# A change to a kernel

A Trainium2 kernel in raw Bass. Each change is traced through the code before it is run; then its result is given, and at the end why.

## The inputs

From the reference program:

~~~python
kernel_name = 'mk_decoder_preln_d1_seqx_r8_c47a27'
~~~

The reference program's inputs, by name, type and shape:

~~~text
x: float32 [4, 256, 256]
ctx_512: float32 [4, 1601, 64]
L0_attn_w_qkv: float32 [768, 256]
L0_attn_b_qkv: float32 [768]
L0_attn_w_out: float32 [256, 256]
L0_attn_b_out: float32 [256]
L0_xattn_Wq: float32 [2048, 256]
L0_xattn_w_kc_q: float32 [16, 128, 192]
L0_xattn_w_kc_kv: float32 [16, 128, 64]
L0_xattn_W_qr: float32 [16, 192, 64]
L0_xattn_W_kr: float32 [16, 64, 64]
L0_xattn_Wo: float32 [256, 2048]
L0_ffn_gate_w: float32 [16, 256]
L0_ffn_w_gate_up: float32 [16, 256, 352]
L0_ffn_w_down: float32 [16, 176, 256]
L0_ffn_shared_gate_up: float32 [256, 704]
L0_ffn_shared_down: float32 [352, 256]
~~~

## The kernel

This version passes the check below. Parts that the changes do not touch are left out, as marked.

~~~python
from contextlib import ExitStack
import numpy as np
import concourse.bass as bass
from concourse import mybir
from concourse.alu_op_type import AluOpType as ALU
B, S, D = 4, 256, 256
L, DC = 1601, 64
H, HK, DQ, R = 16, 128, 192, 64
E, I = 16, 176
P = 128
T = B * S
TT = T // P
KD = D // P
KT = -(-L // P)
LAST = L - (KT - 1) * P
UNITS = 4
G = B * UNITS
C = 4 * S
QT = C // P
CW = 402
NCHUNK = QT * 2
# ... lines 22 to 26 left out
def build(nc, x, ctxk, rope, wqkv, bqk, bvo, wout, wq, wkcq, wqr, wkr, wkckv, wo, gate, ffw, consts, out):
    f32, f32r = mybir.dt.float32, mybir.dt.float32r
    ACT, AX = mybir.ActivationFunctionType, mybir.AxisListType
    es = ExitStack()
    with es:
        def sb(name, shape, dt=f32):
            return es.enter_context(nc.sbuf_tensor(name, shape, dt))
        def sem(name):
            return es.enter_context(nc.semaphore(name))
        x_sb = sb("x_sb", [P, TT, D])
        hT = sb("hT", [P, KD, T])
        A_sb = sb("A_sb", [P, KD, UNITS * 256])
        Bo_sb = sb("Bo_sb", [P, 8, D])
        ident = sb("ident", [P, P])
        rank = sb("rank", [P, TT, E])
        ones64 = sb("ones64", [P, 64])
# ... lines 43 to 49 stand in the diff
        smx = sb("smx", [P, 2, 4, 2])
        big = sb("big", [P, 25088])
        def part(lo, hi, rows=P, **dims):
            a = big[0:rows, lo:hi]
            return a.rearrange("p (a n) -> p a n", **dims) if dims else a
        wq_sb = part(0, 4096, a=H)
        wkcq_sb = part(4096, 7168, a=H)
        qkT = part(7168, 11264, a=4)
        wo_sb = part(7168, 11264, a=H)
        wqkv_sb = part(11264, 12800, a=KD)
        wout_sb = part(12800, 13312, a=KD)
        v_sb = part(13312, 15360, a=TT)
# ... lines 62 to 72 stand in the diff
        accP = big[:, 14336:15360]
        nctx = big[:, 15360:15872]
        est = big[:, 15872:16384]
        corr = big[:, 16384:16896]
# ... lines 77 to 79 left out
        kvn = sb("kvn", [P, 2, KT, DC])
        mxp = sb("mxp", [P, QT, 2])
        mx = sb("mx", [P, QT])
        mrow = sb("mrow", [QT, 2, 2, P], f32r)
        arr = sb("arr", [P, 11264], f32r)
        Q1 = arr[:, 0:2048].rearrange("p (s n) -> p s n", s=2)
        Q2 = arr[:, 2048:4096].rearrange("p (s n) -> p s n", s=2)
        kcat = arr[:, 4096:7424].rearrange("p (s n) -> p s n", s=2)
        khs = arr[:, 7424:10752].rearrange("p (s n) -> p s n", s=2)
# ... lines 89 to 96 left out
        glo = arr[:, 10784:10816]
        wring = big[:, 8192:8192 + 3 * FW].rearrange("p (s n) -> p s n", s=3)
        silu = big[:, 12288:13312].rearrange("p (s n) -> p s n", s=2)
        hsu = big[:, 13312:14336].rearrange("p (s n) -> p s n", s=2)
# ... lines 101 to 107 stand in the diff
            eng.wait_ge(loads[name], 16)
        names = ["x0", "x1", "consts", "wqkv", "bias", "wout", "wkr", "wkckv", "wqr", "gate", "rope"]
        names += [f"wkcq{i}" for i in range(4)] + [f"wq{i}" for i in range(4)] + [f"wo{i}" for i in range(4)]
        for n in names:
# ... lines 112 to 140 stand in the diff
        s_evac = {"act": sem("s_evac_act"), "dve": sem("s_evac_dve")}
        def evacuated(eng, j):
            eng.wait_ge(s_evac[evac_by[j[0]]], done[j])
        s_link = sem("s_link")
# ... lines 145 to 148 left out
        s_smax = sem("s_smax")
        s_probs = sem("s_probs")
        s_const = sem("s_const")
# ... lines 152 to 155 left out
        s_khi = sem("s_khi")
        s_klo = sem("s_klo")
        s_qp = sem("s_qp")
        s_qhi = sem("s_qhi")
        s_qlo = sem("s_qlo")
        s_mch = sem("s_mch")
        s_mrd = sem("s_mrd")
        s_mx = sem("s_mx")
        s_mt = sem("s_mt")
        s_mrow = sem("s_mrow")
        s_mq = sem("s_mq")
        s_sc = sem("s_sc")
        s_exp = sem("s_exp")
        s_pv = sem("s_pv")
        s_addD = sem("s_addD")
        s_addP = sem("s_addP")
        s_acc = sem("s_acc")
        s_ctx = sem("s_ctx")
        s_sum = sem("s_sum")
# ... lines 175 to 179 left out
        s_l3 = sem("s_l3")
# ... lines 181 to 210 left out
        def kgroup(i):
            return range(4 * i, min(4 * i + 4, KT))
# ... lines 213 to 218 left out
        def _(sp):
# ... lines 220 to 241 left out
            sp.wait_ge(s_bank, filled[("S", B - 1)])
# ... lines 243 to 245 left out
            for g in range(-1, G - 1):
                if g >= 0 and g % UNITS == 0 and g // UNITS + 1 < B:
                    sp.wait_ge(s_kraw, g // UNITS + 1)
                    sp.dma_start(kraw[:, :, :], ctxk[g // UNITS + 1]).then_inc(ld_ctx, 16)
                n = g + 1
                sp.wait_ge(s_mrow, n + 1)
                if n >= 2:
                    sp.wait_ge(s_sc, 2 * KT * (n - 1))
                for half in range(2):
                    sp.dma_start(Q2[64 + half:65 + half, n % 2, :].rearrange("o (t q) -> o t q", t=QT).bitcast(f32),
                                 mrow[:, n % 2, half, :].bitcast(f32)).then_inc(s_mq, 16)
            for c in range(NF):
                if c == 0:
                    sp.wait_ge(s_pv, KT * G)
                    sp.wait_ge(s_acc, G)
# ... lines 261 to 264 left out
            for i in range(4):
                sp.wait_ge(s_fin, i + 1)
                sp.dma_start(out[:, 2 * i:2 * i + 2, :], x_sb[:, 2 * i:2 * i + 2, :]).then_inc(s_out, 16)
            sp.wait_ge(s_out, 64)
        @block.tensor
# ... lines 270 to 285 stand in the diff
                if kind in ("LT1", "LT2"):
                    k, half = i % 2, i // 2
                    if j == ("LT1", 0):
# ... lines 289 to 295 stand in the diff
                        arrived(pe, "wqkv")
                    evacuated(pe, ("LT1", 2 * half + 1))
                    for k in range(KD):
                        last = mm(ps[:, bk, :], wqkv_sb[:, k, m * P:(m + 1) * P], hT[:, k, half * 512:half * 512 + 512],
# ... lines 300 to 313 left out
                elif kind == "T":
                    pe.wait_ge(s_probs, i + 1)
# ... lines 316 to 334 left out
                elif kind == "D":
                    if i % 4 == 0:
                        arrived(pe, f"wkcq{i // 4}")
                        arrived(pe, f"wq{i // 4}")
                    for b in range(2):
                        last = mm(ps[0:96, bk, b * D:(b + 1) * D], wkcq_sb[:, i, 96 * b:96 * b + 96], wq_sb[:, i, :],
                                  start=True, stop=True)
# ... lines 342 to 360 stand in the diff
                        arrived(pe, "wkckv")
                    arrived(pe, f"wo{i}")
                    for t in range(2):
                        for r in range(2):
                            hh = 4 * i + 2 * r + t
                            last = mm(ps[64 * r:64 * r + 64, bk, t * D:(t + 1) * D], wkckv_sb[:, hh, :], wo_sb[:, hh, :],
                                      start=True, stop=True)
                elif kind == "K":
                    if i == 0:
                        pe.wait_ge(s_rope, 1)
                    last = key_transposes(bk, 0, i)
# ... lines 372 to 448 stand in the diff
                        if g + 1 < G and slot in SLOTS[CHUNKS[kt]]:
                            max_chunk(g + 1, chunks_beside(kt)[SLOTS[CHUNKS[kt]].index(slot)])
                    scores(g, kt, between)
                    if kt == KT - 1 and g + 2 < G:
# ... lines 453 to 466 left out
                    if g + 1 < G and kt == 11:
                        if g:
                            pe.wait_ge(s_rec, g)
                        if g % UNITS == 2 and g // UNITS + 1 < B:
                            pe.wait_ge(s_klo, 4 * (g // UNITS + 1))
# ... lines 472 to 474 left out
            for i in range(4):
                pe.wait_ge(s_norm, UNITS * (i + 1))
                if i == 0:
                    pe.wait_ge(s_exp, 2 * KT * G)
                    pe.wait_ge(s_ctx, G)
                    pe.wait_ge(s_rec, G)
                for t2 in range(2):
                    for p8 in range(8):
                        u, t = divmod(p8, 2)
                        last = mm(ps[:, i, t2 * D:(t2 + 1) * D], ctxn[:, UNITS * i + u, t * S + t2 * P:t * S + (t2 + 1) * P],
                                  Bo_sb[:, p8, :], start=p8 == 0, stop=p8 == 7)
                last.then_inc(s_o2, 1)
            for i in range(4):
# ... lines 488 to 494 stand in the diff
            pe.wait_ge(s_gs, 2)
            pe.wait_ge(s_x2, 4)
            for t in range(TT):
                terms = [(a, w, k) for k in range(KD) for a, w in ((xhi, ghi), (xlo, ghi), (xhi, glo))]
# ... lines 499 to 502 left out
            def up(n):
# ... lines 504 to 510 left out
                for gu in range(2):
# ... lines 512 to 514 left out
                    for m, (w, a, k) in enumerate(terms):
                        at = (k * 2 + gu) * P
# ... lines 517 to 524 left out
                mm(ps[:, 6, :], whi[0:64, c % 2, FW - P:FW], cT[:, tok], start=True, stop=True).then_inc(s_u, 1)
            def down(n):
# ... lines 527 to 529 left out
                at = 2 * KD * P
# ... lines 531 to 549 left out
        def _(act):
            acts = nc.scalar.activation
            chain = [0]
            nc.scalar.preload_act_table_set("natural_log_exp_and_others")
            def link(ins):
                chain[0] += 1
                ins.then_inc(s_alink, 1)
                act.wait_ge(s_alink, chain[0])
            def ln_estimate(n):
# ... lines 559 to 608 stand in the diff
                    act.wait_ge(s_pv, n - 3)
                    g4, kt4 = divmod(n - 4, KT)
                    if kt4 % 2 == 0:
                        act.wait_ge(s_addD, 6 * g4 + releasedD(kt4))
                    else:
                        act.wait_ge(s_addP, 5 * g4 + releasedP(kt4))
                for half in range(2):
                    act.wait_ge(s_sc, 2 * n + half + 1)
                    acts(probs[0:m, n % 4, half * 512:half * 512 + 512], ps[0:m, half, :], ACT.Exp).then_inc(s_exp, 1)
            def query_high(g):
                act.wait_ge(s_qp, g + 1)
                if g >= 2:
                    act.wait_ge(s_sc, 2 * KT * (g - 1))
                for r in range(2):
                    for dup in range(2):
                        last = acts(Q1[64 * dup:64 * dup + 64, g % 2, 512 * r:512 * r + 512], ps[64 * r:64 * r + 64, 4, :], ACT.Copy)
                last.then_inc(s_qhi, 1)
            def key_high(b, i):
                act.wait_ge(s_ktr, 4 * (b - 1) + i + 1)
                if i == 0 and b >= 2:
                    act.wait_ge(s_sc, 2 * KT * UNITS * (b - 1))
                w = len(kgroup(i)) * P
                at = slice(4 * P * i, 4 * P * i + w)
                acts(kcat[0:64, b % 2, at], ps[0:64, 3, 0:w], ACT.Copy).then_inc(s_khi, 1)
                acts(khs[0:64, b % 2, at], ps[0:64, 3, 0:w], ACT.Copy).then_inc(s_khi, 1)
            def read_context(g):
                act.wait_ge(s_pv, KT * (g + 1))
                if g:
                    act.wait_ge(s_norm, g)
                acts(nctx, ps[:, 2, :], ACT.Copy, scale=-1.0).then_inc(s_ctx, 1)
            def estimate(g):
                act.wait_ge(s_sum, g + 1)
                if g:
# ... lines 642 to 649 stand in the diff
                    if kt == 0 and g:
                        read_context(g - 1)
                    if kt == 3 and g:
                        estimate(g - 1)
# ... lines 654 to 661 left out
            for i in range(4):
                k, half = i % 2, i // 2
                act.wait_ge(s_l3, i + 1)
                acts(xhi[:, k, half * 512:half * 512 + 512], ps[:, 4 + i, :], ACT.Copy).then_inc(s_xhi, 1)
            act.wait_ge(s_rsub, 1)
            acts(rt[:, 1, :, :], rt[:, 0, :, :], ACT.Exp).then_inc(s_rexp, 1)
            def weights_high(c):
# ... lines 669 to 671 left out
                acts(whi[:, c % 2, :], wring[:, c % 3, :], ACT.Copy).then_inc(s_whi, 1)
# ... lines 673 to 676 left out
            acts(cT[0:E + 1, :].rearrange("p (b n) -> p b n", b=2), ps[0:E + 1, 6:8, :], ACT.Copy).then_inc(s_cthi, 1)
# ... lines 678 to 689 left out
        def _(pool):
            chain = [0]
            def link(ins):
                chain[0] += 1
                ins.then_inc(s_plink, 1)
                pool.wait_ge(s_plink, chain[0])
# ... lines 696 to 700 left out
            def rotate(b):
# ... lines 702 to 710 left out
                ins = nc.gpsimd.tensor_tensor(kt2[:, :, hd:DC], kraw[:, :, 0:hd], kcos[:, 1, :, hd:DC], ALU.mult)
# ... lines 712 to 737 left out
            for c in range(NF):
                pool.wait_ge(ld_ffw[c % 3], 16 * (c // 3 + 1))
                pool.wait_ge(s_whi, c + 1)
                nc.gpsimd.tensor_tensor(wlo[:, c % 2, 0:FW - P], wring[:, c % 3, 0:FW - P],
                                        whi[:, c % 2, 0:FW - P].bitcast(f32), ALU.subtract).then_inc(s_wlo, 1)
        @block.vector
        def _(dve):
            V = nc.vector
            chain = [0]
            def link(ins):
                chain[0] += 1
                ins.then_inc(s_link, 1)
                dve.wait_ge(s_link, chain[0])
            def layer_norm(n, half):
                for t in range(4):
                    ins = V.bn_stats(stats[:, t, :], x_sb[:, 4 * half + t, :])
                link(ins)
                for t in range(4):
                    ins = V.bn_aggr(mv[:, t, :], stats[:, t, :])
                link(ins)
                V.tensor_scalar(lnw[:, 0, :], mv[:, :, 1], EPS, None, ALU.add).then_inc(s_ln_var, 1)
                dve.wait_ge(s_ln_est, n + 1)
                link(V.tensor_tensor(lnw[:, 3, :], lnw[:, 2, :], lnw[:, 2, :], ALU.mult))
# ... lines 761 to 827 stand in the diff
                    dve.wait_ge(s_const, 1)
                for r in range(2):
                    last = V.tensor_tensor(Q2[0:64, g % 2, 512 * r:512 * r + 512], ps[64 * r:64 * r + 64, 4, :],
                                           Q1[0:64, g % 2, 512 * r:512 * r + 512].bitcast(f32), ALU.subtract)
                last.then_inc(s_qlo, 1)
            def key_low(b, i):
                dve.wait_ge(s_khi, 8 * b + 2 * (i + 1))
                w = len(kgroup(i)) * P
                at = slice(4 * P * i, 4 * P * i + w)
                V.tensor_tensor(kcat[64:128, b % 2, at], ps[0:64, 3, 0:w], kcat[0:64, b % 2, at].bitcast(f32),
                                ALU.subtract).then_inc(s_klo, 1)
            def max_chunk(g, i):
                dve.wait_ge(s_mch, NCHUNK * g + i + 1)
                if i == 0 and g:
                    dve.wait_ge(s_mx, g)
                t, half = divmod(i, 2)
                V.reduce_max(mxp[:, t, half:half + 1], ps[:, 4 + 2 * half:6 + 2 * half, 0:CW], AX.XY).then_inc(s_mrd, 1)
            def reduce_chunks(g):
                dve.wait_ge(s_mrd, NCHUNK * (g + 1))
                if g:
                    dve.wait_ge(s_mt, g)
                V.reduce_max(mx[:, :], mxp[:, :, :], AX.X).then_inc(s_mx, 1)
            def max_rows(g):
                dve.wait_ge(s_mt, g + 1)
                if g >= 2:
                    dve.wait_ge(s_mq, 32 * (g - 1))
                link(V.tensor_scalar(mrow[:, g % 2, 0, :], ps[0:QT, 3, 0:P], -1.0, None, ALU.mult))
                V.scalar_tensor_tensor(out=mrow[:, g % 2, 1, :], in0=ps[0:QT, 3, 0:P], scalar=-1.0,
                                       in1=mrow[:, g % 2, 0, :].bitcast(f32), op0=ALU.mult, op1=ALU.subtract).then_inc(s_mrow, 1)
            def add_even(g, kt):
# ... lines 858 to 860 left out
                dve.wait_ge(s_exp, 2 * n + 2)
                a = accD[:, g % 2, :]
                if kt == 2:
                    if g >= 2:
                        dve.wait_ge(s_sum, g - 1)
                    V.tensor_tensor(a, probs[:, (n - 2) % 4, :], probs[:, n % 4, :], ALU.add).then_inc(s_addD, 1)
                else:
                    dve.wait_ge(s_addD, 6 * g + releasedD(kt) - 1)
                    V.tensor_tensor(a[0:m], a[0:m], probs[0:m, n % 4, :], ALU.add).then_inc(s_addD, 1)
            def combine(g):
# ... lines 871 to 873 left out
                V.tensor_tensor(a, a, accP, ALU.add).then_inc(s_acc, 1)
            def reciprocal_sum(g):
                dve.wait_ge(s_est, g + 1)
                if g:
# ... lines 878 to 889 stand in the diff
                        combine(g - 1)
                    if kt == 4 and g:
                        reciprocal_sum(g - 1)
                    todo = list(chunks_beside(kt)) if g + 1 < G else []
# ... lines 894 to 910 left out
            dve.wait_ge(s_sc, 2 * KT * G)
            V.tensor_copy(ghi, gate_sb[:, :]).then_inc(s_gs, 1)
            dve.wait_ge(s_gs, 1)
            V.tensor_tensor(glo, gate_sb[:, :], ghi.bitcast(f32), ALU.subtract).then_inc(s_gs, 1)
            V.memset(cT.bitcast(f32), 0.0).then_inc(s_c0, 1)
            for half in range(2):
                for i in (2 * half, 2 * half + 1):
                    dve.wait_ge(s_o2, i + 1)
                    xt = x_sb[:, 2 * i:2 * i + 2, :]
                    V.tensor_tensor(xt, xt, ps[:, i, :].rearrange("p (t n) -> p t n", t=2), ALU.add).then_inc(s_x2, 1)
                    dve.wait_ge(s_x2, i + 1)
                layer_norm(4 + half, half)
            for i in range(4):
                k, half = i % 2, i // 2
                at = slice(half * 512, half * 512 + 512)
# ... lines 926 to 971 left out
            for i in range(4):
                xt = x_sb[:, 2 * i:2 * i + 2, :]
# ... lines 974 to 998 left out
def kernel(x, ctx_512, L0_attn_w_qkv, L0_attn_b_qkv, L0_attn_w_out, L0_attn_b_out, L0_xattn_Wq, L0_xattn_w_kc_q,
# ... lines 1000 to 1003 left out
    A = np.asarray
# ... lines 1005 to 1015 left out
    arrays = {
# ... lines 1017 to 1020 left out
        "bqk": A(L0_attn_b_qkv)[:2 * D].reshape(4, P).T,
        "bvo": np.broadcast_to(np.stack([A(L0_attn_b_qkv)[2 * D:], A(L0_attn_b_out)])[None], (P, 2, D)),
        "wout": _rows(A(L0_attn_w_out).T, KD),
# ... lines 1024 to 1030 stand in the diff
        "ffw": np.concatenate([gup, down, sel], axis=2),
        "consts": consts,
    }
    nc = bacc.Bacc("TRN2", target_bir_lowering=False, num_devices=1)
    feeds, args = {}, []
    for name, a in arrays.items():
        a = np.ascontiguousarray(a)
        feeds["in_" + name] = a
        args.append(nc.dram_tensor("in_" + name, a.shape, mybir.dt.from_np(a.dtype), kind="ExternalInput").ap())
# ... lines 1040 to 1043 left out
~~~

## The check

Each version is built for the chip and then run in the instruction-level simulator with its race detector on. The run must end, and the outputs must be finite and agree with the reference within bounds. A version can fail by a data race, a semaphore race, a deadlock, NaN or inf, wrong values, a read of memory that it has not written, or a refusal by the build. The simulator fills memory that was never written with NaN and refuses most reads of bytes that still belong to an earlier tile.

## Change 1, to the kernel above

~~~diff
--- before.py
+++ after.py
@@ -43,7 +43,7 @@
         bqk_sb = sb("bqk_sb", [P, 4])
         bvo_sb = sb("bvo_sb", [P, 2, D])
         gate_sb = sb("gate_sb", [P, KD * E])
-        xn = sb("xn", [P, 4, D])
+        xn = sb("xn", [P, 2, 4, D])
         stats = sb("stats", [P, 4, 6])
         mv = sb("mv", [P, 4, 2])
         lnw = sb("lnw", [P, 5, 4])
@@ -62,11 +62,11 @@
         pr = big[:, 15360:16384].rearrange("p (s q k) -> p s q k", s=2, q=2)
         prT = part(16384, 16896, a=2)
         cxT = big[:, 16896:17920].rearrange("p (s k n) -> p s k n", s=2, k=KD)
-        wkr_sb = part(17920, 18944, R, a=H)
+        wkr_sb = part(17920, 18432, a=H // 2)
         wkckv_sb = part(18944, 19968, HK, a=H)
         wqr_sb = big[0:96, 19968:22016].rearrange("p (h b r) -> p h b r", h=H, b=2)
-        DT = big[0:96, 22016:23040].rearrange("p (s b n) -> p s b n", s=2, b=2)
-        ET = part(23040, 25088, R, a=8)
+        DT = big[0:96, 22016:24064].rearrange("p (s b n) -> p s b n", s=4, b=2)
+        ET = part(24064, 25088, a=4)
         ctxn = part(0, 8192, a=G)
         probs = part(8192, 12288, a=4)
         accD = part(12288, 14336, a=2)
@@ -101,7 +101,7 @@
         hful = big[:, 14336:15360].rearrange("p (s n) -> p s n", s=2)
         rt = big[:, 17000:17000 + 6 * TT * E].rearrange("p (a t e) -> p a t e", a=6, t=TT)
         rs = sb("rs", [P, 6, TT])
-        comb = sb("comb", [P, TT, E + 1])
+        comb = big[:, 18000:18000 + TT * (E + 1)].rearrange("p (t e) -> p t e", t=TT)
         ps = es.enter_context(nc.psum_tensor("ps", [P, 8, 512], f32))
         loads = {}
         def arrived(eng, name):
@@ -112,29 +112,36 @@
             loads[n] = sem("ld_" + n)
         ld_ctx = sem("ld_ctx")
         ld_ffw = [sem(f"ld_ffw{i}") for i in range(3)]
-        def head_jobs(h):
-            return [("D", h), ("E", h)]
-        self_jobs = [("S", 0), ("S", 1), ("T", 0), ("S", 2), ("C", 0), ("T", 1), ("O", 0), ("S", 3), ("C", 1), ("T", 2),
-                     ("O", 1), ("LN2", 0), ("C", 2), ("T", 3), ("O", 2), ("C", 3), ("O", 3), ("LN2", 1)]
-        jobs = [("LN1", 0), ("LN1", 1), ("LT1", 0), ("LT1", 1), ("LT1", 2), ("LT1", 3)]
-        jobs += [("QK", m) for m in range(8)] + [("V", j) for j in range(4)]
-        h = 0
-        for j in self_jobs:
+        early = """LN1.0 LN1.1 LT1.0 LT1.1 QK.0 QK.1 QK.2 QK.3 LT1.2 LT1.3 V.0 S.0 QK.4 S.1 V.1 QK.5 T.0 QK.6 C.0 T.1
+                   QK.7 V.2 O.0 C.1 V.3 D.0 O.1 LN2.0 D.1 D.2 E.0 D.3 K.0 K.1 E.1 K.2 K.3 LT2.0 LT2.1 A.0 D.4 D.5 QP.0"""
+        late = """D.6 E.2 S.2 D.7 S.3 E.3 T.2 D.8 C.2 T.3 A.1 O.2 C.3 D.9 D.10 O.3 LN2.1 E.4 D.11 D.12 E.5 LT2.2 LT2.3
+                  A.2 D.13 D.14 E.6 D.15 W.0 E.7 W.1 A.3 W.2 W.3"""
+        early, late = ([(a, int(b)) for a, b in (w.split(".") for w in text.split())] for text in (early, late))
+        jobs = list(early)
+        step = 0
+        for n, j in enumerate(late):
             jobs.append(j)
-            if j[0] in "SCTO":
-                jobs += head_jobs(h)
-                h += 1
-                if h % 4 == 0:
-                    jobs.append(("A", h // 4 - 1))
-        assert h == H
-        jobs += [("W", u) for u in range(4)] + [("LT2", i) for i in range(4)] + [("K", i) for i in range(4)]
+            if n >= 2 and step < NCHUNK and j[0] != "LN2":
+                jobs.append(("M", step))
+                step += 1
+                if step == NCHUNK:
+                    jobs.append(("MX", 0))
+            if j == ("LT2", 3):
+                jobs += [("MT", 0), ("MR", 0)]
+            if j == ("D", 14):
+                jobs.append(("QP", 1))
+        OTHER = ("LN1", "LN2", "QP", "M", "MX", "MT", "MR")
         evac_by = {"LT1": "act", "QK": "act", "V": "dve", "S": "act", "T": "act", "C": "dve", "O": "dve", "D": "act",
                    "E": "dve", "A": "dve", "W": "act", "LT2": "act", "K": "dve"}
-        bank_jobs = [j for j in jobs if j[0][:2] != "LN"]
-        bank_of, filled, done = {}, {}, {}
+        bank_jobs = [j for j in jobs if j[0] not in OTHER]
+        bank_of, filled, done, before, user = {}, {}, {}, {}, {}
         count = {"act": 0, "dve": 0}
         for i, j in enumerate(bank_jobs):
-            bank_of[j], filled[j] = i % 8, i + 1
+            bank_of[j] = i % 8 if j in early else i % 3
+            filled[j], before[j] = i + 1, user.get(bank_of[j])
+            user[bank_of[j]] = j
+            if j in early:
+                early_user = dict(user)
             count[evac_by[j[0]]] += 1
             done[j] = count[evac_by[j[0]]]
         s_bank = sem("s_bank")
@@ -270,16 +277,90 @@
         def _(pe):
             mm = nc.tensor.matmul
             def fresh_bank(j):
-                i = filled[j] - 1
-                if i >= 8:
-                    evacuated(pe, bank_jobs[i - 8])
+                if before[j]:
+                    evacuated(pe, before[j])
             def key_transposes(out_bank, b, i):
                 for n, kt in enumerate(kgroup(i)):
                     last = nc.tensor.transpose(ps[0:DC, out_bank, n * P:(n + 1) * P], kvn[:, b % 2, kt, :], ident[:, :])
                 return last
+            def scores(g, kt, between):
+                n, b, m = KT * g + kt, g // UNITS, P if kt < KT - 1 else LAST
+                if kt == 0:
+                    pe.wait_ge(s_qhi, g + 1)
+                    pe.wait_ge(s_qlo, g + 1)
+                for half in range(2):
+                    cols = slice(half * 512, half * 512 + 512)
+                    if n:
+                        pe.wait_ge(s_exp, 2 * n - 1 + half)
+                    mm(ps[0:m, half, :], kcat[:, b % 2, kt * P:kt * P + m], Q1[:, g % 2, cols], start=True, stop=False)
+                    if kt == 0 and half == 0:
+                        pe.wait_ge(s_mq, 32 * (g + 1))
+                    mm(ps[0:m, half, :], khs[:, b % 2, kt * P:kt * P + m], Q2[:, g % 2, cols],
+                       start=False, stop=True).then_inc(s_sc, 1)
+                    between(half)
+            def context(n, between=lambda slot: None):
+                g, kt = n // KT, n % KT
+                m = P if kt < KT - 1 else LAST
+                if kt == 0 and g:
+                    pe.wait_ge(s_ctx, g)
+                for r in range(2):
+                    pe.wait_ge(s_exp, 2 * n + r + 1)
+                    last = mm(ps[64 * r:64 * r + 64, 2, :], kvn[0:m, (g // UNITS) % 2, kt, :],
+                              probs[0:m, n % 4, r * 512:r * 512 + 512], start=kt == 0, stop=kt == KT - 1)
+                    if r == 0:
+                        between(2)
+                last.then_inc(s_pv, 1)
+                between(3)
+            def project_queries(g):
+                b, u = g // UNITS, g % UNITS
+                if g >= 1:
+                    pe.wait_ge(s_mrd, NCHUNK * g)
+                if g == 0:
+                    evacuated(pe, ("LT2", 1))
+                    for bank in range(3, 8):
+                        evacuated(pe, early_user[bank])
+                if g == 1:
+                    pe.wait_ge(s_qhi, 1)
+                    pe.wait_ge(s_qlo, 1)
+                for t in range(2):
+                    for k in range(KD):
+                        last = mm(ps[:, 4, t * S:(t + 1) * S], A_sb[:, k, u * 256 + t * P:u * 256 + (t + 1) * P],
+                                  hT[:, k, b * S:(b + 1) * S], start=k == 0, stop=k == KD - 1)
+                last.then_inc(s_qp, 1)
+            def max_chunk(g, i):
+                c = NCHUNK * g + i
+                if i == 0:
+                    pe.wait_ge(s_qhi, g + 1)
+                    pe.wait_ge(s_qlo, g + 1)
+                if i >= 2 or g:
+                    pe.wait_ge(s_mrd, c - 1)
+                t, half = divmod(i, 2)
+                for q in range(2):
+                    at = (2 * half + q) * CW
+                    last = mm(ps[:, 4 + 2 * (c % 2) + q, 0:CW], Q1[:, g % 2, t * P:(t + 1) * P],
+                              kcat[:, (g // UNITS) % 2, at:at + CW], start=True, stop=True)
+                last.then_inc(s_mch, 1)
+            def transpose_max(g):
+                pe.wait_ge(s_mx, g + 1)
+                nc.tensor.transpose(ps[0:QT, 3, 0:P], mx[:, :], ident[:, :]).then_inc(s_mt, 1)
+            def add_up(g):
+                pe.wait_ge(s_acc, g + 1)
+                if g + 1 < G:
+                    pe.wait_ge(s_mrow, g + 2)
+                for r in range(2):
+                    last = mm(ps[64 * r:64 * r + 64, 3, :], ones64[:, :], accD[:, g % 2, r * 512:r * 512 + 512],
+                              start=True, stop=True)
+                last.then_inc(s_sum, 1)
             for kind, i in jobs:
                 j = (kind, i)
-                if kind[:2] == "LN":
+                if kind == "QP":
+                    evacuated(pe, ("A", i))
+                    project_queries(i)
+                elif kind == "M":
+                    max_chunk(0, i)
+                elif kind == "MT":
+                    transpose_max(0)
+                if kind in OTHER:
                     continue
                 bk = bank_of[j]
                 fresh_bank(j)
@@ -289,7 +370,7 @@
                         pe.wait_ge(loads["consts"], 32)
                     pe.wait_ge(s_xn, (half + 1) if kind == "LT1" else half + 3)
                     for t in range(4):
-                        last = nc.tensor.transpose(ps[:, bk, t * P:(t + 1) * P], xn[:, t, k * P:(k + 1) * P], ident[:, :])
+                        last = nc.tensor.transpose(ps[:, bk, t * P:(t + 1) * P], xn[:, half, t, k * P:(k + 1) * P], ident[:, :])
                 elif kind == "QK":
                     m, half = i % 4, i // 4
                     if i == 0:
@@ -342,19 +423,21 @@
                 elif kind == "E":
                     if i == 0:
                         arrived(pe, "wqr")
-                    evacuated(pe, ("D", i))
+                    evacuated(pe, ("D", 2 * i + 1))
                     for b in range(2):
-                        last = mm(ps[0:R, bk, 0:D], wqr_sb[:, i, b, :], DT[:, i % 2, b, :], start=b == 0, stop=b == 1)
+                        for r in range(2):
+                            last = mm(ps[R * r:R * r + R, bk, 0:D], wqr_sb[:, 2 * i + r, b, :], DT[:, (2 * i + r) % 4, b, :],
+                                      start=b == 0, stop=b == 1)
                 elif kind == "A":
                     if i == 0:
                         arrived(pe, "wkr")
-                    evacuated(pe, ("E", 4 * i + 3))
+                    evacuated(pe, ("E", 2 * i + 1))
                     for k in range(KD):
                         for r in range(2):
                             for t in range(2):
-                                hh = 4 * i + 2 * r + t
+                                pair, rows = 2 * i + r, slice(R * t, R * t + R)
                                 at = k * 256 + t * P + r * 64
-                                last = mm(ps[:, bk, at:at + 64], ET[:, hh % 8, k * P:(k + 1) * P], wkr_sb[:, hh, :],
+                                last = mm(ps[:, bk, at:at + 64], ET[rows, pair % 4, k * P:(k + 1) * P], wkr_sb[rows, pair, :],
                                           start=True, stop=True)
                 elif kind == "W":
                     if i == 0:
@@ -372,77 +455,6 @@
                 last.then_inc(s_bank, 1)
             pe.wait_ge(s_evac["act"], count["act"])
             pe.wait_ge(s_evac["dve"], count["dve"])
-            def scores(g, kt, between):
-                n, b, m = KT * g + kt, g // UNITS, P if kt < KT - 1 else LAST
-                if kt == 0:
-                    pe.wait_ge(s_qhi, g + 1)
-                    pe.wait_ge(s_qlo, g + 1)
-                for half in range(2):
-                    cols = slice(half * 512, half * 512 + 512)
-                    if n:
-                        pe.wait_ge(s_exp, 2 * n - 1 + half)
-                    mm(ps[0:m, half, :], kcat[:, b % 2, kt * P:kt * P + m], Q1[:, g % 2, cols], start=True, stop=False)
-                    if kt == 0 and half == 0:
-                        pe.wait_ge(s_mq, 32 * (g + 1))
-                    mm(ps[0:m, half, :], khs[:, b % 2, kt * P:kt * P + m], Q2[:, g % 2, cols],
-                       start=False, stop=True).then_inc(s_sc, 1)
-                    between(half)
-            def context(n, between=lambda slot: None):
-                g, kt = n // KT, n % KT
-                m = P if kt < KT - 1 else LAST
-                if kt == 0 and g:
-                    pe.wait_ge(s_ctx, g)
-                for r in range(2):
-                    pe.wait_ge(s_exp, 2 * n + r + 1)
-                    last = mm(ps[64 * r:64 * r + 64, 2, :], kvn[0:m, (g // UNITS) % 2, kt, :],
-                              probs[0:m, n % 4, r * 512:r * 512 + 512], start=kt == 0, stop=kt == KT - 1)
-                    if r == 0:
-                        between(2)
-                last.then_inc(s_pv, 1)
-                between(3)
-            def project_queries(g):
-                b, u = g // UNITS, g % UNITS
-                if g >= 1:
-                    pe.wait_ge(s_mrd, NCHUNK * g)
-                if g == 0:
-                    evacuated(pe, ("LT2", 3))
-                if g == 1:
-                    pe.wait_ge(s_qhi, 1)
-                    pe.wait_ge(s_qlo, 1)
-                for t in range(2):
-                    for k in range(KD):
-                        last = mm(ps[:, 4, t * S:(t + 1) * S], A_sb[:, k, u * 256 + t * P:u * 256 + (t + 1) * P],
-                                  hT[:, k, b * S:(b + 1) * S], start=k == 0, stop=k == KD - 1)
-                last.then_inc(s_qp, 1)
-            def max_chunk(g, i):
-                c = NCHUNK * g + i
-                if i == 0:
-                    pe.wait_ge(s_qhi, g + 1)
-                    pe.wait_ge(s_qlo, g + 1)
-                if i >= 2 or g:
-                    pe.wait_ge(s_mrd, c - 1)
-                t, half = divmod(i, 2)
-                for q in range(2):
-                    at = (2 * half + q) * CW
-                    last = mm(ps[:, 4 + 2 * (c % 2) + q, 0:CW], Q1[:, g % 2, t * P:(t + 1) * P],
-                              kcat[:, (g // UNITS) % 2, at:at + CW], start=True, stop=True)
-                last.then_inc(s_mch, 1)
-            def transpose_max(g):
-                pe.wait_ge(s_mx, g + 1)
-                nc.tensor.transpose(ps[0:QT, 3, 0:P], mx[:, :], ident[:, :]).then_inc(s_mt, 1)
-            def add_up(g):
-                pe.wait_ge(s_acc, g + 1)
-                if g + 1 < G:
-                    pe.wait_ge(s_mrow, g + 2)
-                for r in range(2):
-                    last = mm(ps[64 * r:64 * r + 64, 3, :], ones64[:, :], accD[:, g % 2, r * 512:r * 512 + 512],
-                              start=True, stop=True)
-                last.then_inc(s_sum, 1)
-            project_queries(0)
-            for i in range(NCHUNK):
-                max_chunk(0, i)
-            transpose_max(0)
-            project_queries(1)
             for g in range(G):
                 for kt in range(KT):
                     def between(slot, g=g, kt=kt):
@@ -488,7 +500,7 @@
                 k, half = i % 2, i // 2
                 pe.wait_ge(s_xn, 5 + half)
                 for t in range(4):
-                    last = nc.tensor.transpose(ps[:, 4 + i, t * P:(t + 1) * P], xn[:, t, k * P:(k + 1) * P], ident[:, :])
+                    last = nc.tensor.transpose(ps[:, 4 + i, t * P:(t + 1) * P], xn[:, half, t, k * P:(k + 1) * P], ident[:, :])
                 last.then_inc(s_l3, 1)
             pe.wait_ge(s_xhi, 4)
             pe.wait_ge(s_xlo, 4)
@@ -559,50 +571,6 @@
                 act.wait_ge(s_ln_var, n + 1)
                 link(acts(lnw[:, 1, :], lnw[:, 0, :], ACT.Ln))
                 acts(lnw[:, 2, :], lnw[:, 1, :], ACT.Exp, scale=-0.5).then_inc(s_ln_est, 1)
-            for kind, i in jobs:
-                j = (kind, i)
-                if kind in ("LN1", "LN2"):
-                    ln_estimate(i + (2 if kind == "LN2" else 0))
-                    continue
-                if kind == "K":
-                    act.wait_ge(s_bank, filled[j])
-                    w = len(kgroup(i)) * P
-                    if i == 0:
-                        act.wait_ge(s_const, 1)
-                    at = slice(4 * P * i, 4 * P * i + w)
-                    acts(kcat[0:64, 0, at], ps[0:64, bank_of[j], 0:w], ACT.Copy).then_inc(s_khi, 1)
-                    acts(khs[0:64, 0, at], ps[0:64, bank_of[j], 0:w], ACT.Copy).then_inc(s_khi, 1)
-                    continue
-                if evac_by[kind] != "act":
-                    continue
-                act.wait_ge(s_bank, filled[j])
-                bk = ps[:, bank_of[j], :]
-                if kind in ("LT1", "LT2"):
-                    k, half = i % 2, i // 2
-                    last = acts(hT[:, k, half * 512:half * 512 + 512], bk, ACT.Copy)
-                elif kind == "QK":
-                    m, half = i % 4, i // 4
-                    if i == 0:
-                        act.wait_ge(loads["bias"], 32)
-                    last = acts(qkT[:, m, half * 512:half * 512 + 512], bk, ACT.Identity, bias=bqk_sb[:, m:m + 1])
-                elif kind == "S":
-                    act.wait_ge(s_smax, i + 1)
-                    if i >= 2:
-                        act.wait_ge(s_bank, filled[("T", i - 2)])
-                    for q in range(2):
-                        last = acts(pr[:, i % 2, q, :], bk[:, q * S:(q + 1) * S], ACT.Exp, scale=D ** -0.5,
-                                    bias=smx[:, i % 2, 1, q:q + 1], accum_out=smx[:, i % 2, 2, q:q + 1])
-                elif kind == "T":
-                    if i:
-                        act.wait_ge(s_bank, filled[("C", i - 1)])
-                    last = acts(prT[:, :, :], bk.rearrange("p (k q) -> p k q", k=2), ACT.Copy)
-                elif kind == "D":
-                    if i >= 2:
-                        act.wait_ge(s_bank, filled[("E", i - 2)])
-                    last = acts(DT[:, i % 2, :, :], bk[0:96].rearrange("p (b n) -> p b n", b=2), ACT.Copy)
-                elif kind == "W":
-                    last = acts(Bo_sb[:, 2 * i:2 * i + 2, :], bk.rearrange("p (t n) -> p t n", t=2), ACT.Copy)
-                last.then_inc(s_evac["act"], 1)
             def exponentials(g, kt):
                 n, m = KT * g + kt, P if kt < KT - 1 else LAST
                 if n >= 4:
@@ -642,8 +610,54 @@
                     act.wait_ge(s_rec, g)
                 link(acts(est, ps[:, 3, :], ACT.Ln))
                 acts(est, est, ACT.Exp, scale=-1.0).then_inc(s_est, 1)
-            query_high(0)
-            query_high(1)
+            for kind, i in jobs:
+                j = (kind, i)
+                if kind in ("LN1", "LN2"):
+                    ln_estimate(i + (2 if kind == "LN2" else 0))
+                    continue
+                if kind == "QP":
+                    query_high(i)
+                if kind in OTHER:
+                    continue
+                if kind == "K":
+                    act.wait_ge(s_bank, filled[j])
+                    w = len(kgroup(i)) * P
+                    if i == 0:
+                        act.wait_ge(s_const, 1)
+                    at = slice(4 * P * i, 4 * P * i + w)
+                    acts(kcat[0:64, 0, at], ps[0:64, bank_of[j], 0:w], ACT.Copy).then_inc(s_khi, 1)
+                    acts(khs[0:64, 0, at], ps[0:64, bank_of[j], 0:w], ACT.Copy).then_inc(s_khi, 1)
+                    continue
+                if evac_by[kind] != "act":
+                    continue
+                act.wait_ge(s_bank, filled[j])
+                bk = ps[:, bank_of[j], :]
+                if kind in ("LT1", "LT2"):
+                    k, half = i % 2, i // 2
+                    last = acts(hT[:, k, half * 512:half * 512 + 512], bk, ACT.Copy)
+                elif kind == "QK":
+                    m, half = i % 4, i // 4
+                    if i == 0:
+                        act.wait_ge(loads["bias"], 32)
+                    last = acts(qkT[:, m, half * 512:half * 512 + 512], bk, ACT.Identity, bias=bqk_sb[:, m:m + 1])
+                elif kind == "S":
+                    act.wait_ge(s_smax, i + 1)
+                    if i >= 2:
+                        act.wait_ge(s_bank, filled[("T", i - 2)])
+                    for q in range(2):
+                        last = acts(pr[:, i % 2, q, :], bk[:, q * S:(q + 1) * S], ACT.Exp, scale=D ** -0.5,
+                                    bias=smx[:, i % 2, 1, q:q + 1], accum_out=smx[:, i % 2, 2, q:q + 1])
+                elif kind == "T":
+                    if i:
+                        act.wait_ge(s_bank, filled[("C", i - 1)])
+                    last = acts(prT[:, :, :], bk.rearrange("p (k q) -> p k q", k=2), ACT.Copy)
+                elif kind == "D":
+                    if i >= 4:
+                        act.wait_ge(s_bank, filled[("E", i // 2 - 2)])
+                    last = acts(DT[:, i % 4, :, :], bk[0:96].rearrange("p (b n) -> p b n", b=2), ACT.Copy)
+                elif kind == "W":
+                    last = acts(Bo_sb[:, 2 * i:2 * i + 2, :], bk.rearrange("p (t n) -> p t n", t=2), ACT.Copy)
+                last.then_inc(s_evac["act"], 1)
             for g in range(G):
                 for kt in range(KT):
                     exponentials(g, kt)
@@ -761,67 +775,12 @@
                 link(V.tensor_tensor(lnw[:, 3, :], lnw[:, 3, :], lnw[:, 0, :], ALU.mult))
                 link(V.tensor_scalar(lnw[:, 3, :], lnw[:, 3, :], -0.5, 1.5, ALU.mult, ALU.add))
                 link(V.tensor_tensor(lnw[:, 4, :], lnw[:, 3, :], lnw[:, 2, :], ALU.mult))
-                if n in (1, 2, 3):
-                    j = {1: ("LT1", 1), 2: ("LT1", 3), 3: ("LT2", 1)}[n]
-                    dve.wait_ge(s_bank, filled[j])
-                elif n == 4:
-                    dve.wait_ge(s_bank, filled[("LT2", 3)])
-                elif n == 5:
-                    dve.wait_ge(s_l3, 2)
+                if n >= 2:
+                    dve.wait_ge(s_bank, filled[("LT1" if n < 4 else "LT2", 2 * half + 1)])
                 for t in range(4):
-                    ins = V.tensor_scalar(xn[:, t, :], x_sb[:, 4 * half + t, :], mv[:, t, 0:1], lnw[:, 4, t:t + 1],
+                    ins = V.tensor_scalar(xn[:, half, t, :], x_sb[:, 4 * half + t, :], mv[:, t, 0:1], lnw[:, 4, t:t + 1],
                                           ALU.subtract, ALU.mult)
                 ins.then_inc(s_xn, 1)
-            for kind, i in jobs:
-                j = (kind, i)
-                if kind == "LN1":
-                    arrived(dve, f"x{i}")
-                    layer_norm(i, i)
-                elif kind == "LN2":
-                    layer_norm(2 + i, i)
-                elif kind == "S":
-                    dve.wait_ge(s_bank, filled[j])
-                    if i >= 2:
-                        dve.wait_ge(s_probs, i - 1)
-                    link(V.reduce_max(smx[:, i % 2, 0, :], ps[:, bank_of[j], :].rearrange("p (q k) -> p q k", q=2), AX.X))
-                    V.tensor_scalar(smx[:, i % 2, 1, :], smx[:, i % 2, 0, :], -D ** -0.5, None, ALU.mult).then_inc(s_smax, 1)
-                elif kind == "T":
-                    evacuated(dve, ("S", i))
-                    link(V.reciprocal(smx[:, i % 2, 3, :], smx[:, i % 2, 2, :]))
-                    for q in range(2):
-                        ins = V.tensor_scalar(pr[:, i % 2, q, :], pr[:, i % 2, q, :], smx[:, i % 2, 3, q:q + 1], None, ALU.mult)
-                    ins.then_inc(s_probs, 1)
-                elif kind == "K":
-                    w = len(kgroup(i)) * P
-                    at = slice(4 * P * i, 4 * P * i + w)
-                    dve.wait_ge(s_khi, 2 * (i + 1))
-                    V.tensor_tensor(kcat[64:128, 0, at], ps[0:64, bank_of[j], 0:w], kcat[0:64, 0, at].bitcast(f32),
-                                    ALU.subtract).then_inc(s_evac["dve"], 1)
-                elif evac_by[kind] == "dve":
-                    dve.wait_ge(s_bank, filled[j])
-                    bk = ps[:, bank_of[j], :]
-                    if kind == "V":
-                        if i == 0:
-                            dve.wait_ge(loads["bias"], 32)
-                        ins = V.tensor_tensor(v_sb[:, 2 * i:2 * i + 2, :], bk.rearrange("p (t n) -> p t n", t=2),
-                                              bvo_sb[:, 0:1, :].broadcast_to([P, 2, D]), ALU.add)
-                    elif kind == "C":
-                        if i >= 2:
-                            dve.wait_ge(s_bank, filled[("O", i - 2)])
-                        ins = V.tensor_copy(cxT[:, i % 2, :, :], bk.rearrange("p (k n) -> p k n", k=2))
-                    elif kind == "O":
-                        xt = x_sb[:, 2 * i:2 * i + 2, :]
-                        link(V.tensor_tensor(xt, xt, bk.rearrange("p (t n) -> p t n", t=2), ALU.add))
-                        ins = V.tensor_tensor(xt, xt, bvo_sb[:, 1:2, :].broadcast_to([P, 2, D]), ALU.add)
-                    elif kind == "E":
-                        if i >= 8:
-                            dve.wait_ge(s_bank, filled[("A", i // 4 - 2)])
-                        ins = V.tensor_copy(ET[:, i % 8, :], bk[0:R, 0:D])
-                    elif kind == "A":
-                        ins = V.tensor_copy(A_sb[:, :, i * 256:(i + 1) * 256], bk.rearrange("p (k n) -> p k n", k=2))
-                    ins.then_inc(s_evac["dve"], 1)
-                    if kind == "O":
-                        evacuated(dve, j)
             def query_low(g):
                 dve.wait_ge(s_qhi, g + 1)
                 if g == 0:
@@ -878,12 +837,66 @@
                     dve.wait_ge(s_norm, g)
                 link(V.tensor_tensor(corr, est, ps[:, 3, :], ALU.mult))
                 V.scalar_tensor_tensor(out=corr, in0=corr, scalar=-2.0, in1=est, op0=ALU.add, op1=ALU.mult).then_inc(s_rec, 1)
-            query_low(0)
-            for i in range(NCHUNK):
-                max_chunk(0, i)
-            reduce_chunks(0)
-            max_rows(0)
-            query_low(1)
+            for kind, i in jobs:
+                j = (kind, i)
+                if kind == "LN1":
+                    arrived(dve, f"x{i}")
+                    layer_norm(i, i)
+                elif kind == "LN2":
+                    layer_norm(2 + i, i)
+                elif kind == "QP":
+                    query_low(i)
+                elif kind == "M":
+                    max_chunk(0, i)
+                elif kind == "MX":
+                    reduce_chunks(0)
+                elif kind == "MR":
+                    max_rows(0)
+                elif kind == "MT":
+                    pass
+                elif kind == "S":
+                    dve.wait_ge(s_bank, filled[j])
+                    if i >= 2:
+                        dve.wait_ge(s_probs, i - 1)
+                    link(V.reduce_max(smx[:, i % 2, 0, :], ps[:, bank_of[j], :].rearrange("p (q k) -> p q k", q=2), AX.X))
+                    V.tensor_scalar(smx[:, i % 2, 1, :], smx[:, i % 2, 0, :], -D ** -0.5, None, ALU.mult).then_inc(s_smax, 1)
+                elif kind == "T":
+                    evacuated(dve, ("S", i))
+                    link(V.reciprocal(smx[:, i % 2, 3, :], smx[:, i % 2, 2, :]))
+                    for q in range(2):
+                        ins = V.tensor_scalar(pr[:, i % 2, q, :], pr[:, i % 2, q, :], smx[:, i % 2, 3, q:q + 1], None, ALU.mult)
+                    ins.then_inc(s_probs, 1)
+                elif kind == "K":
+                    w = len(kgroup(i)) * P
+                    at = slice(4 * P * i, 4 * P * i + w)
+                    dve.wait_ge(s_khi, 2 * (i + 1))
+                    V.tensor_tensor(kcat[64:128, 0, at], ps[0:64, bank_of[j], 0:w], kcat[0:64, 0, at].bitcast(f32),
+                                    ALU.subtract).then_inc(s_evac["dve"], 1)
+                elif evac_by[kind] == "dve":
+                    dve.wait_ge(s_bank, filled[j])
+                    bk = ps[:, bank_of[j], :]
+                    if kind == "V":
+                        if i == 0:
+                            dve.wait_ge(loads["bias"], 32)
+                        ins = V.tensor_tensor(v_sb[:, 2 * i:2 * i + 2, :], bk.rearrange("p (t n) -> p t n", t=2),
+                                              bvo_sb[:, 0:1, :].broadcast_to([P, 2, D]), ALU.add)
+                    elif kind == "C":
+                        if i >= 2:
+                            dve.wait_ge(s_bank, filled[("O", i - 2)])
+                        ins = V.tensor_copy(cxT[:, i % 2, :, :], bk.rearrange("p (k n) -> p k n", k=2))
+                    elif kind == "O":
+                        xt = x_sb[:, 2 * i:2 * i + 2, :]
+                        link(V.tensor_tensor(xt, xt, bk.rearrange("p (t n) -> p t n", t=2), ALU.add))
+                        ins = V.tensor_tensor(xt, xt, bvo_sb[:, 1:2, :].broadcast_to([P, 2, D]), ALU.add)
+                    elif kind == "E":
+                        if i >= 4:
+                            dve.wait_ge(s_bank, filled[("A", i // 2 - 2)])
+                        ins = V.tensor_copy(ET[:, i % 4, :], bk[:, 0:D])
+                    elif kind == "A":
+                        ins = V.tensor_copy(A_sb[:, :, i * 256:(i + 1) * 256], bk.rearrange("p (k n) -> p k n", k=2))
+                    ins.then_inc(s_evac["dve"], 1)
+                    if kind == "O":
+                        evacuated(dve, j)
             for g in range(G):
                 for kt in range(KT):
                     if kt == 1 and g:
@@ -1024,7 +1037,7 @@
         "wq": A(L0_xattn_Wq).reshape(H, HK, D).transpose(1, 0, 2),
         "wkcq": A(L0_xattn_w_kc_q).transpose(1, 0, 2),
         "wqr": A(L0_xattn_W_qr).reshape(H, 2, 96, R).transpose(2, 0, 1, 3),
-        "wkr": A(L0_xattn_W_kr).transpose(2, 0, 1),
+        "wkr": A(L0_xattn_W_kr).reshape(H // 2, 2, DC, R).transpose(1, 3, 0, 2).reshape(P, H // 2, DC),
         "wkckv": A(L0_xattn_w_kc_kv).transpose(1, 0, 2),
         "wo": A(L0_xattn_Wo).reshape(D, H, HK).transpose(2, 1, 0),
         "gate": A(L0_ffn_gate_w).T.reshape(KD, P, E).transpose(1, 0, 2).reshape(P, KD * E),
~~~

### Trace

1. Hunks, in order.
- `xn` becomes [P,2,4,D], 4096 more bytes per partition.
- `wkr_sb` becomes [128,8,64] at 17920:18432. `DT` gets four slots at 22016:24064. `ET` gets four slots of 128 rows at 24064:25088.
- `comb` moves into `big` at 18000:18136.
- The job list becomes `early` and `late`, with M, MX, MT, MR and QP added. Early banks are `i % 8`, late banks `i % 3`. `before` replaces the index i-8.
- PE: helpers move up, E handles head pairs, A reads 64-row halves, and the prologue of the cross-attention goes into the job loop.
- ACT and DVE: the job loops move below the helpers. Among the waits removed: layer-norm n=1 on LT1.1, and LT2.3 inside `project_queries(0)`.
- Host: `wkr` is repacked.

2. Space. The printed tiles come to 49776 words, or 199104 bytes, with `xn` doubled and `comb` out. Tiles in the lines left out cannot be added, so no total can be formed. The net growth is 4096 - 544 = 3552 bytes. Nothing printed shows an overflow.

3. `big` layout. DT needs 4*2*256 = 2048 words and ends at 24064; ET needs 4*256 = 1024 and ends at 25088; wkr needs 8*64 = 512. `rt` ends at 17768, below `comb`. `comb` lies on dead wkr bytes: A.3 reads wkr before the PE's `pe.wait_ge(s_evac["dve"], count["dve"])`, long before routing. The lines that write `comb` are left out; an early initialisation of it would be a hazard, but none is printed.

4. `xn`. Calls n=0 and n=1 write halves 0 and 1 for the first time, so the lost wait of n=1 guards nothing. n=2 waits for LT1.1, n=3 for LT1.3, n=4 for LT2.1 and n=5 for LT2.3, each the last reader of that half. PE waits on s_xn at 1, 2, 3, 4, 5 and 6 still match.

5. Early banks by hand. LT1.0 is index 0, V.0 is 8 (bank 0), C.0 16, D.0 23 (bank 7), K.0 to K.3 are 29, 30, 32 and 33 (banks 5, 6, 0, 1), LT2.0 and LT2.1 are 34 and 35 (banks 2, 3), A.0 36 (bank 4), and D.4, D.5 are 37, 38 (banks 5, 6). E.1 holds bank 7. Does QP.0 enter bank 4 too soon? `evacuated(pe, early_user[bank])` for 3 to 7 waits for LT2.1, A.0, D.4, D.5 and E.1, which frees every bank M and MT will use.

6. Late banks. D.6 is index 39 on bank 0 after K.2, E.2 on bank 1 after K.3, S.2 on bank 2 after LT2.0; from then on each job waits for the job three earlier. M alternates 4,5 and 6,7. MT has bank 3. No late job touches those banks. The last jobs W.1 to W.3 are drained by the two count waits before scores use banks 0 and 1.

7. kcat for M0. It is written in rows 0:64 by ACT and 64:128 by DVE. K.3's DVE evacuation follows `dve.wait_ge(s_khi, 8)`, and E.2's `fresh_bank` waits for K.3 before M0 is issued. M also waits for s_qhi and s_qlo. The order is complete.

8. Could three banks deadlock? M0 follows S.2 and M15 follows D.11, then MX. DVE handles S.2, M0, M1, S.3, M2, E.3, M3, T.2 in PE's order. PE's T.2 waits for s_probs 3; DVE reaches it after E.3, already filled, and after ACT's S.2. T.3 needs C.2 filled, which precedes it. LT2.2 needs s_xn 4; LN2.1 follows O.3 on DVE, and ACT's estimate follows D.10, both filled earlier. MT needs s_mx, issued after M15. QP.1 needs A.1, s_mrd 16 and s_qlo 1, all behind it. The printed waits form no cycle.

9. Rings. D.4 on ACT waits for E.0, D.8 for E.2, D.15 for E.5: each is the previous reader of slot i%4 and precedes it on PE. E.4 waits for A.0, E.7 for A.1, which read those ET slots. E.7 waits for D.15, A.3 for E.7. Each producer is earlier in the list.

10. Head mapping. E.p puts head 2p+r into rows 64r. A reads pair 2i+r, half t, which is head 4i+2r+t as before. The host transpose (1,3,0,2) gives row t*64+R index, column (pair, DC). Values agree. In E, two accumulation groups are open in one bank, but on quadrants 0-1 and 2-3; the Trainium skill's PSUM page makes the zero region bank by written quadrant, so one start does not clear the other.

11. A's operands. Both start at partition 0 or 64, so they match. But t=0 and t=1 are different 64-row tiles writing one bank and the same quadrants in succession, with no semaphore between. The PSUM page says different row tiles may not access one bank at the same time and that this raises a collision or gives wrong sums. So this is a real hazard on the chip. Columns are disjoint. The TensorE page says matmuls start and end in program order, which does not remove the overlap. Whether the simulator's detector models row-tile overlap is not shown; by bytes the writes never touch.

12. hT. LT2.0 and LT2.1 overwrite columns 0:512 after all QK and V matmuls in PE order; QP.0 reads columns 0:256 after `evacuated(pe, ("LT2", 1))`. LT2.2 and LT2.3 touch only 512:1024.

13. Lines left out: the waits inside S and C. S.0 now precedes QK.4 and C.0 precedes V.3; a wait there on the last QK or V would hang. The lines are not printed, so no finding rests on them. S.0 needs only QK.0-3, and C.0 needs only V.0. K's rope and context loads are likewise not printed in full.

14. Weighing. Rings, banks, head mapping and job order close on printed waits. The riskiest new access is A's pair of row tiles into one bank, disjoint in columns and issued in order by one engine; a bank-conflict report there is the first failure to expect, ahead of a hang from the unprinted S and C waits. For the kcat read by M0, `evacuated(pe, before[j])` at E.2 is the closing line. The forecast is a pass, with the row tiles as the main doubt.

Verdict before the run: it passes the check (chance of passing: 64 in 100).

### Result

The version failed with a data race.

~~~text
PsumBankConflict: PSUM bank conflict (core 0): PE WRITE(ps) and the earlier PE WRITE(ps) both use PSUM bank 4, partitions 0-31, and nothing orders them: the earlier instruction is PE instruction #118 and engine PE is only synchronized with PE instructions through #104. PSUM collision: two Tensor Engine matmuls from different row tiles (stationary operands at SBUF partitions 0 and 64, tiling mode 64x128) write the same PSUM bank quadrant (partitions 0-127 and 0-127) without ordering. The PE array runs different row tiles of one tiling mode concurrently; on trn2 this is NRT error 1004 (PSUM_COLLISION) at 4 or more fp32 columns per matmul and silently wrong sums at 1-2 columns.
Prior Instruction I-410 :  PE Matmult wait:S[s_evac_dve]>=12 out=[dt.float32@ps_set+2048:[[4096, 128], [1, 64]]] in=[dt.float32@big_set+17920:[[25088, 64], [1, 64]], dt.float32@big_set+24064:[[25088, 64], [1, 128]]] start_tensor_calc=True stop_tensor_calc=True tile_size=(64, 128) tile_position=(0, 0) 
Current Instruction I-411 :  PE Matmult out=[dt.float32@ps_set+2176:[[4096, 128], [1, 64]]] in=[dt.float32@big_set+1623552:[[25088, 64], [1, 64]], dt.float32@big_set+1629696:[[25088, 64], [1, 128]]] start_tensor_calc=True stop_tensor_calc=True tile_size=(64, 128) tile_position=(64, 0) 
~~~

## Trying a fix

Step 11 found this. I-410 and I-411 are the first `t=0` and `t=1` matmuls of A.0 in bank 4, with row tiles (0, 0) and (64, 0) and columns 64 words long. A repair must complete the low-row matmuls before the high-row ones start. No other printed place pairs row tiles in one bank.

~~~diff
--- before.py
+++ after.py
@@ -146,4 +146,5 @@
             done[j] = count[evac_by[j[0]]]
         s_bank = sem("s_bank")
+        s_arow = sem("s_arow")
         s_evac = {"act": sem("s_evac_act"), "dve": sem("s_evac_dve")}
         def evacuated(eng, j):
@@ -433,7 +434,10 @@
                         arrived(pe, "wkr")
                     evacuated(pe, ("E", 2 * i + 1))
-                    for k in range(KD):
-                        for r in range(2):
-                            for t in range(2):
+                    for t in range(2):
+                        if t == 1:
+                            last.then_inc(s_arow, 1)
+                            pe.wait_ge(s_arow, i + 1)
+                        for k in range(KD):
+                            for r in range(2):
                                 pair, rows = 2 * i + r, slice(R * t, R * t + R)
                                 at = k * 256 + t * P + r * 64
~~~

Each A job now runs four matmuls on rows 0:64, waits for the fourth to complete, then runs four on rows 64:128. `s_arow` reaches 1 to 4, one step per job, and the next increment follows the wait. The final matmul still raises `s_bank`. Columns, operands and SBUF space stay the same. One semaphore is added, whose total cannot be counted from the print. The run stopped at A.0, so a later fault in an unprinted line remains the main risk. Chance of passing: 81 in 100.

The patched version passed the check.

The run confirms that the wait on `s_arow` orders the row tiles and that the check meets no second fault, in the simulator only, since the patched version was not run on a chip. The low-row matmuls did not have to come first, as the text before the patch says: the opposite order with a wait, or a separate bank for each row tile, would also remove the conflict. The patch cures the fault and changes no values or banks. It gives up the overlap of the low-row and high-row matmuls inside each A job. The packed `ET` and `wkr_sb` and the new job order stay, and the printed code shows no other place to mend.

## Why change 1 failed

The Trainium skill's PSUM page gives the deciding rule: different row tiles may not write one bank at the same time, and software has to order them. It goes by bank and quadrant, so disjoint columns do not help. In the old kernel the head index sat in the free dimension, `ET[:, hh % 8, ...]`, so every A matmul used the same row tile. The skill measured error 1004 on a chip at four or more columns.

The trace in hindsight. Step 11 called the row tiles "a real hazard on the chip", then discounted it: "Whether the simulator's detector models row-tile overlap is not shown; by bytes the writes never touch." Disjoint bytes are no defence under the rule the step had just cited, and the check lists races as failures. Step 14 named "a bank-conflict report there" as the first failure to expect and still forecast a pass.

Two findings that the patched version still rests on hold. Step 6's "from then on each job waits for the job three earlier" is right: D.7, index 42, is the first to wait three back, for D.6. Step 9's "D.4 on ACT waits for E.0, D.8 for E.2, D.15 for E.5" is right, since `i // 2 - 2` gives 0, 2 and 5.

To carry over. When a change packs operands into partition halves, list each matmul's start partition beside its output bank: two different row tiles of one tiling mode writing one bank and quadrant need a wait or an explicit drain between them or separate banks, even with disjoint columns.
